# A change to a kernel

A Trainium2 kernel in Tile for eight cores. Each change is traced through the code before it is run; then its result is given, and at the end why.

## The inputs

From the reference program:

~~~python
kernel_name = 'mk_conv_seq_d1_conv_nchw512_be1c3b'
_drawn_inputs = setup_float32
def setup_float32(seed: int = 0):
    np.random.seed(seed)
    _w = jnp.asarray
    def _rec_inputs():
        import jax
        import jax.numpy as jnp
        _gk = jax.random.key(0)
        x = 7.22e-05 + 1 * jax.random.normal(jax.random.fold_in(_gk, 1), (16, 512, 32, 32), jnp.float32)
        return x
    x = _rec_inputs()
    def _L0_conv_setup():
        import jax, jax.numpy as jnp
        import numpy as np
        EPS_W = 0.0001
        EPS_PIX = 1e-08
        B_CONTRIB = 0.3
        def normalize_weight(w, eps=EPS_W):
            O = w.shape[0]
            fan_in = w.size // O
            wf = w.reshape(O, fan_in)
            n = jnp.linalg.norm(wf, axis=1, keepdims=True)
            alpha = np.float32(np.sqrt(1.0 / fan_in, dtype=np.float32))
            return (wf / (eps + alpha * n)).reshape(w.shape)
        def pixnorm(x, eps=EPS_PIX):
            return x / jnp.sqrt(jnp.mean(x * x, axis=-1, keepdims=True) + eps)
        key = jax.random.key(0)
        k1, k2, k3 = jax.random.split(key, 3)
        B, C, H, W = (16, 512, 32, 32)
        x = jax.random.normal(k1, (B, C, H, W), dtype=jnp.float32)
        w_proj = jax.random.normal(k2, (3 * C, C, 1, 1), dtype=jnp.float32)
        w_out = jax.random.normal(k3, (C, C, 1, 1), dtype=jnp.float32)
        return {'x': x, 'w_proj': w_proj, 'w_out': w_out}
    _L0_conv_all = _L0_conv_setup()
    _L0_conv_in = {k: v for k, v in _L0_conv_all.items() if k in ('w_proj', 'w_out', )}
    del _L0_conv_all
    return {
        "x": x,
        "L0_conv_w_proj": _L0_conv_in["w_proj"],
        "L0_conv_w_out": _L0_conv_in["w_out"],
    }
def setup_float32(seed=0):
    import zlib
    import numpy as np
    out = dict(_drawn_inputs(seed))
    spreads = {}
    factors = {}
    for name, (base, spread) in spreads.items():
        noise = np.random.default_rng([zlib.crc32(name.encode()), seed]).standard_normal(out[name].shape)
        drawn = base * np.exp(spread * noise) if base else spread * noise
        out[name] = jnp.asarray(drawn.astype(out[name].dtype))
    for name, factor in factors.items():
        out[name] = (out[name] * factor).astype(out[name].dtype)
    return out
def setup_inputs():
    return {k: jnp.asarray(v).astype(jnp.bfloat16) for k, v in setup_float32(0).items()}
~~~

## The kernel

This version passes the check below.

~~~python
import heapq
import math
from collections import deque
from concourse import mybir, bass
from concourse.libnrt import PhysicalAddress, get_dma_mask_from_physical, logical_to_physical_core_id
from concourse.masks import make_identity
BF = mybir.dt.bfloat16
F32 = mybir.dt.float32
ACT = mybir.ActivationFunctionType
ALU = mybir.AluOpType
ET = mybir.EngineType
AX = mybir.AxisListType
NB, CT, NP, NQ, N = 2, 4, 4, 4, 1024
WIN, NST, NMM = 2, 2, 4
EPS_W, EPS_PIX, B_C = 1e-4, 1e-8, 0.3
A_C = 1.0 - B_C
DIV = math.sqrt(A_C * A_C + B_C * B_C)
def input_shard_spec():
    return {"x": (("core_a", "core_b", "hbm"), None, None, None)}
def kernel(tc, ins, outs):
    nc = tc.nc
    x, wp, wo, out = ins["x"], ins["L0_conv_w_proj"], ins["L0_conv_w_out"], outs[0]
    PE, V, S, G = nc.tensor, nc.vector, nc.scalar, nc.gpsimd
    xv = x[:, :, :, :].rearrange("b (t p) h w -> b p t (h w)", p=128)
    ov = out[:, :, :, :].rearrange("b (t p) h w -> b t p (h w)", p=128)
    wpv = wp[:, :, :, :].rearrange("(p e t d) c u v -> e d p t (c u v)", p=NP, e=2, t=3, d=64)
    wov = wo[:, :, :, :].rearrange("(t p) c u v -> p t (c u v)", p=128)
    events = [(0, 0, 4, 0, 512), (0, 0, 4, 512, 512), (1, 0, 4, 0, 512), (1, 0, 4, 512, 256),
              (1, 0, 2, 768, 256), (1, 2, 2, 768, 256)]
    from contextlib import ExitStack
    with ExitStack() as es:
        pool = lambda name, bufs, **k: es.enter_context(tc.tile_pool(name=name, bufs=bufs, **k))
        cp = pool("const", 1)
        dp = pool("dram", 1, space=bass.MemoryType.DRAM)
        wk = pool("work", 3)
        qkp = pool("qk", 4)
        ppool = pool("probs", 5)
        ps_s = pool("ps_s", NST, space=bass.MemoryType.PSUM)
        ps_m = pool("ps_m", NMM, space=bass.MemoryType.PSUM)
        land = [dp.tile([7, nt, 128, nf], BF, name=f"land{i}") for i, (b, t0, nt, f0, nf) in enumerate(events)]
        ys = [cp.tile([128, nt, nf], BF, name=f"y{i}") for i, (b, t0, nt, f0, nf) in enumerate(events)]
        cc = es.enter_context(tc.collective(
            replica_groups=[list(range(8))], shared_outs=[l[:] for l in land], sems=len(events)))
        es.enter_context(tc.manual_schedule(engines={ET.PE, ET.Pool, ET.DVE, ET.Activation}))
        wr = cp.tile([128, NP, 3, 512], BF, name="wr")
        wor = cp.tile([128, CT, 512], BF, name="wor")
        xs = [cp.tile([128, CT, N], BF, name=f"x{b}") for b in range(NB)]
        for e, q in ((0, nc.sync), (1, nc.scalar)):
            q.dma_start(out=wr[e * 64:e * 64 + 64, 0], in_=wpv[e][:, 0])
        for f, q in ((0, nc.sync), (512, nc.scalar)):
            q.dma_start(out=xs[0][:, :, f:f + 512], in_=xv[0][:, :, f:f + 512])
        for p in range(1, NP):
            for e in range(2):
                nc.sync.dma_start(out=wr[e * 64:e * 64 + 64, p], in_=wpv[e][:, p])
        nc.sync.dma_start(out=wor[:], in_=wov)
        nc.sync.dma_start(out=xs[1][:], in_=xv[1])
        ident = cp.tile([128, 128], BF, name="ident")
        make_identity(nc, ident[:])
        epsc = cp.tile([128, 1], F32, name="epsc")
        G.memset(epsc[:], EPS_PIX)
        S.preload_act_table_set("natural_log_exp_and_others")
        ev, seq, free = [], [0], dict(PE=0.0, ACT=0.0, DVE=0.0, POOL=0.0)
        done, mm, nm = {}, [0.0] * NMM, [0]
        def push(t, chain):
            if chain:
                seq[0] += 1
                heapq.heappush(ev, (t, seq[0], chain))
        def drain_events(t):
            while ev and ev[0][0] <= t:
                t0, _, chain = heapq.heappop(ev)
                opts, mark = chain[0]
                if isinstance(opts, (int, float)):
                    e = t0 + opts
                else:
                    eng, dur, emit = min(opts, key=lambda o: max(t0, free[o[0]]) + o[1])
                    e = free[eng] = max(t0, free[eng]) + dur
                    emit()
                if mark is not None:
                    mark(e)
                push(e + 60, chain[1:])
        def dn(*name):
            return lambda e: done.__setitem__(name, e + 100)
        def fr(*name):
            k = nm[0] % NMM
            nm[0] += 1
            mm[k] = 1e17
            def mark(e):
                mm[k] = e + 60
                if name:
                    done[name] = e + 100
            return mark
        wnorm = cp.tile([128, 16], F32, name="wnorm")
        wscale = cp.tile([128, 16], F32, name="wscale")
        wT = [cp.tile([128, CT, 384], BF, name=f"wT{p}") for p in range(NP)]
        woT = [cp.tile([128, CT, 128], BF, name=f"woT{c}") for c in range(CT)]
        def w_prep(srcs, col, mul, names, t0):
            n, left, ws_ = len(srcs), [len(srcs)], wscale[:, col:col + len(srcs)]
            def square(i, act):
                sq = wk.tile([128, 512], BF, name="wsq")
                acc = wnorm[:, col + i:col + i + 1]
                if act:
                    S.activation(sq[:], srcs[i], ACT.Square, accum_out=acc)
                else:
                    V.scalar_tensor_tensor(out=sq[:], in0=srcs[i], scalar=1.0, in1=srcs[i], op0=ALU.mult, op1=ALU.mult,
                                           accum_out=acc)
            def root():
                S.activation(ws_, wnorm[:, col:col + n], ACT.Ln)
                S.activation(ws_, ws_, ACT.Exp, scale=0.5)
            def inv():
                V.tensor_scalar(ws_, ws_, EPS_W * math.sqrt(512.0), 1.0 / mul, op0=ALU.add, op1=ALU.mult)
                V.reciprocal(ws_, ws_)
            def scale(i):
                scaled[names[i]] = wk.tile([128, 512], BF, name="ws", bufs=6)
                V.tensor_scalar(scaled[names[i]][:], srcs[i], wscale[:, col + i:col + i + 1], None, op0=ALU.mult)
            def last(e):
                left[0] -= 1
                if not left[0]:
                    push(e + 60, [([("ACT", 200, root)], None), ([("DVE", 200, inv)], None)] +
                         [([("DVE", 260, lambda i=i: scale(i))], dn("s", *names[i])) for i in range(n)])
            for i in range(n):
                push(t0, [([("ACT", 620, lambda i=i: square(i, True)), ("DVE", 600, lambda i=i: square(i, False))], last)])
        scaled = {}
        def w_transpose(name, dst):
            pt = ps_m.tile([128, CT, 128], BF, name="pt", tag="mm")
            for c in range(CT):
                PE.transpose(pt[:, c, :], scaled[name][:, c * 128:c * 128 + 128], ident[:])
            return [([("DVE", 331, lambda: V.tensor_copy(dst, pt[:]))], fr(*name))]
        qkv = {}
        def qkv_proj(b, p, t):
            if t == 0:
                d = dict(
                    raw=wk.tile([128, 8, 384], BF, name="raw"), ve=qkp.tile([128, 8, 2, 65], BF, name="ve"),
                    qkT=qkp.tile([128, 2, N], BF, name="qkT"), ms=wk.tile([128, 8, 6], F32, name="ms"),
                    r=wk.tile([128, 8, 6], BF, name="r"), qkn=wk.tile([128, 8, 256], BF, name="qkn"))
                qkv[b, p] = d
                G.memset(d["ve"][:, :, :, 64:65], 1.0)
            d = qkv[b, p]
            raw, ms, r = d["raw"], d["ms"], d["r"]
            pm = ps_m.tile([128, 384], F32, name="pm", tag="mm")
            for c in range(CT):
                PE.matmul(pm[:], xs[b][:, c, t * 128:t * 128 + 128], wT[p][:, c, :], start=c == 0, stop=c == CT - 1)
            chain = [([("DVE", 465, lambda: V.tensor_copy(raw[:, t, :], pm[:])),
                       ("ACT", 500, lambda: S.copy(raw[:, t, :], pm[:]))], fr())]
            if t % 2:
                two = raw[:, t - 1:t + 1, :]
                sq = [None]
                def square(act):
                    sq[0] = wk.tile([128, 2, 384], BF, name="sq")
                    if act:
                        S.activation(sq[0][:], two, ACT.Square)
                    else:
                        G.tensor_tensor(sq[0][:], two, two, op=ALU.mult)
                chain.append(([("ACT", 750, lambda: square(True)), ("POOL", 1600, lambda: square(False))], None))
                chain.append(([("DVE", 865, lambda: V.tensor_reduce(
                    ms[:, t - 1:t + 1, :], sq[0][:].rearrange("p t (s d) -> p t s d", d=64), axis=AX.X, op=ALU.add))],
                    dn("R", b, p, t)))
            if t % 4 == 3:
                hs = slice(t - 3, t + 1)
                rw = raw[:, hs, :].rearrange("p t (s d) -> p t s d", d=64)
                def root():
                    ln = wk.tile([128, 4, 6], F32, name="ln")
                    S.activation(ln[:], ms[:, hs, :], ACT.Ln, bias=epsc[:, 0:1], scale=1.0 / 64)
                    S.activation(r[:, hs, :], ln[:], ACT.Exp, scale=-0.5)
                def qk_(eng):
                    eng.tensor_tensor(d["qkn"][:, hs, :].rearrange("p t (s d) -> p t s d", d=64), rw[:, :, 0:4, :],
                                      r[:, hs, 0:4].unsqueeze(3).to_broadcast([128, 4, 4, 64]), op=ALU.mult)
                def v_():
                    G.tensor_tensor(d["ve"][:, hs, :, 0:64], rw[:, :, 4:6, :],
                                    r[:, hs, 4:6].unsqueeze(3).to_broadcast([128, 4, 2, 64]), op=ALU.mult)
                chain.append(([("ACT", 400, root)], None))
                chain.append(([("POOL", 1900, lambda: qk_(G)), ("DVE", 1140, lambda: qk_(V))], dn("A", b, p, t)))
                chain.append(([("POOL", 1000, v_)], dn("V", b, p, t // 4)))
            return chain
        def qkv_transpose(b, p, h):
            d = qkv[b, p]
            pt = ps_m.tile([128, 2, 512], BF, name="pt", tag="mm")
            for s_ in range(2):
                for i in range(4):
                    PE.transpose(pt[:, s_, i * 128:i * 128 + 128], d["qkn"][:, h * 4 + i, s_ * 128:s_ * 128 + 128], ident[:])
            return [([("DVE", 600, lambda: V.tensor_copy(d["qkT"][:, :, h * 512:h * 512 + 512], pt[:])),
                  ("ACT", 960, lambda: S.copy(d["qkT"][:, :, h * 512:h * 512 + 512], pt[:]))], fr("T", b, p, h))]
        probs = {}
        def scores(u, jj):
            b, p, q = u
            if jj == 0:
                probs[u] = ppool.tile([128, 4, 2, 2, 256], BF, name="P")
            qkT = qkv[b, p]["qkT"]
            st = ps_s.tile([128, 2, 2, 256], F32, name="st")
            for k in range(2):
                j = 2 * jj + k
                for e in range(2):
                    sl = slice(e * 64, e * 64 + 64)
                    PE.matmul(st[:, e, k, :], qkT[sl, 1, j * 128:j * 128 + 128], qkT[sl, 0, q * 256:q * 256 + 256],
                              start=True, stop=True)
            return st
        def exps(u, jj, st):
            S.activation(probs[u][:, jj], st[:], ACT.Exp, scale=0.125)
        oall, oT = {}, {}
        def av(u):
            b, p, q = u
            P, ve = probs[u], qkv[b, p]["ve"]
            po = ps_m.tile([128, 2, 2, 65], F32, name="po", tag="mm")
            for e in range(2):
                for i in range(2):
                    for j in range(8):
                        PE.matmul(po[:, i, e, :], P[:, j // 2, e, j % 2, i * 128:i * 128 + 128], ve[:, j, e, :],
                                  start=j == 0, stop=j == 7)
            def norm():
                oall[u] = wk.tile([128, 2, 2, 64], BF, name="oall")
                rl = wk.tile([128, 2, 2], F32, name="rl")
                V.reciprocal(rl[:], po[:, :, :, 64])
                V.tensor_tensor(oall[u][:], po[:, :, :, 0:64], rl[:].unsqueeze(3).to_broadcast([128, 2, 2, 64]), op=ALU.mult)
            return [([("DVE", 450, norm)], fr("AV", u))]
        def o_transpose(u):
            b, p, q = u
            if (b, q) not in oT:
                oT[b, q] = cp.tile([128, NP, 256], BF, name=f"oT{b}_{q}")
            pt = ps_m.tile([128, 256], BF, name="pt", tag="mm")
            for i in range(2):
                PE.transpose(pt[:, i * 128:i * 128 + 128], oall[u][:, i].rearrange("p e d -> p (e d)"), ident[:])
            return [([("DVE", 200, lambda: V.tensor_copy(oT[b, q][:, p, :], pt[:])),
                  ("ACT", 350, lambda: S.copy(oT[b, q][:, p, :], pt[:]))], fr("OT", u))]
        def out_proj(b, q, ch):
            pm = ps_m.tile([128, 2, 256], F32, name="pm", tag="mm")
            for c in range(2):
                for p in range(NP):
                    PE.matmul(pm[:, c, :], woT[2 * ch + c][:, p, :], oT[b, q][:, p, :], start=p == 0, stop=p == NP - 1)
            for n, (eb, t0, nt, f0, nf) in enumerate(events):
                if eb == b and t0 <= 2 * ch < t0 + nt and f0 <= q * 256 < f0 + nf:
                    break
            dst = ys[n][:, 2 * ch - t0:2 * ch - t0 + 2, q * 256 - f0:q * 256 - f0 + 256]
            def res():
                V.scalar_tensor_tensor(out=dst, in0=xs[b][:, 2 * ch:2 * ch + 2, q * 256:q * 256 + 256], scalar=A_C / DIV,
                                       in1=pm[:], op0=ALU.mult, op1=ALU.add)
            chain = [([("DVE", 598, res)], fr("Y", b, q, ch))]
            if 2 * ch + 2 == t0 + nt and q * 256 + 256 == f0 + nf:
                chain.append(([("POOL", 500, lambda: send(n))], None))
                chain.append((10000 if n < 2 else 0, None))
                chain.append(([("POOL", 500, lambda: receive(n))], None))
            return chain
        first = [True]
        def send(n):
            b, t0, nt, f0, nf = events[n]
            y, ld, sem = ys[n], land[n], cc.sems[n]
            for arm in tc.SwitchCoreId([ET.Pool, ET.SP], n=128):
                r = arm.logical % 8
                if r == 0:
                    if first[0]:
                        cc.wait_entry_barrier(synchronizes=[ld[:]])
                    nc.sync.dma_start(out=ov[b, t0:t0 + nt, :, f0:f0 + nf].rearrange("t p f -> p t f"), in_=y[:])
                else:
                    pa = PhysicalAddress.from_phys(logical_to_physical_core_id(arm.logical - r, 0))
                    mask = get_dma_mask_from_physical(arm.pa.phys, pa.phys)
                    cc.remote_dma(ld[r - 1].rearrange("t p f -> p t f"), y[:], remote_sem=sem,
                                  pid=pa.pnc, routing_id=pa.rid, dma_engine_mask=mask)
            first[0] = False
        def receive(n):
            b, t0, nt, f0, nf = events[n]
            ld, sem = land[n], cc.sems[n]
            for arm in tc.SwitchCoreId([ET.Pool, ET.SP], n=128):
                if arm.logical % 8 == 0:
                    tot = 0
                    for rr in range(1, 8):
                        ph = logical_to_physical_core_id(arm.logical + rr, 0)
                        tot += get_dma_mask_from_physical(ph, arm.pa.phys).bit_count()
                    cc.wait_inc(sem, tot, acquire=[ld[:]])
                    for rr in range(1, 8):
                        nc.sync.dma_start(out=ov[2 * rr + b, t0:t0 + nt, :, f0:f0 + nf], in_=ld[rr - 1])
        units = [(0, p, q) for p in range(NP) for q in range(NQ)]
        units += [(1, p, q) for p in range(NP) for q in range(2)] + [(1, p, q) for q in range(2, NQ) for p in range(NP)]
        pos = {u: n for n, u in enumerate(units)}
        first_use = {}
        for n, (b, p, q) in enumerate(units):
            first_use.setdefault((b, p), n)
        work = []
        def add(urg, cost, needs, name, emit):
            work.append((urg, len(work), cost, needs, name, emit))
        for (b, p), n in first_use.items():
            if b == 0:
                for t in range(3):
                    add(n - 8.0, 264, [("s", "w", p, t)], ("w", p, t),
                        lambda p=p, t=t: w_transpose(("w", p, t), wT[p][:, :, t * 128:t * 128 + 128]))
            for t in range(8):
                add(n - 6 + 0.4 * t - 9 * (n == 0), 790, [("w", p, t) for t in range(3)], ("A", b, p, t),
                    lambda b=b, p=p, t=t: qkv_proj(b, p, t))
            for h in range(2):
                add(n - 2.5 - 9 * (n == 0), 528, [("A", b, p, 4 * h + 3)], ("T", b, p, h), lambda b=b, p=p, h=h: qkv_transpose(b, p, h))
        for c in range(CT):
            add(13, 264, [("s", "wo", c)], ("wo", c), lambda c=c: w_transpose(("wo", c), woT[c][:]))
        for n, u in enumerate(units):
            b, p, q = u
            add(n + 1.6, 1056, [("P", u), ("V", b, p, 0), ("V", b, p, 1)], ("AV", u), lambda u=u: av(u))
            add(n + 2.6, 132, [("AV", u)], ("OT", u), lambda u=u: o_transpose(u))
        for b in range(NB):
            for q in range(NQ):
                last = max(pos[b, p, q] for p in range(NP))
                for ch in range(2):
                    add(last + 3.2, 1050,
                        [("OT", (b, p, q)) for p in range(NP)] + [("wo", c) for c in range(2 * ch, 2 * ch + 2)],
                        ("Y", b, q, ch), lambda b=b, q=q, ch=ch: out_proj(b, q, ch))
        work.sort(key=lambda w: w[:2])
        st_free, ns = [0.0] * NST, 0
        tiles = deque((u, jj) for u in units for jj in range(4))
        for p, t0 in enumerate((3500.0, 9000.0, 22000.0, 40000.0)):
            w_prep([wr[:, p, t_, :] for t_ in range(3)], 3 * p, 1.0, [("w", p, t_) for t_ in range(3)], t0)
        w_prep([wor[:, c, :] for c in range(CT)], 12, B_C / DIV, [("wo", c) for c in range(CT)], 55000.0)
        t = 5000.0
        HOR, SLACK, BAL = 9.0, 1600.0, 10000.0
        while work or tiles:
            drain_events(t)
            cur = pos[tiles[0][0]] if tiles else 99
            def start(need):
                return max([done.get(z, 1e18) for z in need], default=0.0)
            def pick(t, cur):
                if mm[nm[0] % NMM] <= t:
                    for i, w in enumerate(work):
                        if w[0] > cur + HOR:
                            break
                        if start(w[3]) <= t:
                            return i
                return None
            if tiles:
                n, tl = 0, list(tiles)[:WIN]
                for i, (u, jj) in enumerate(tl):
                    b, p, q = u
                    need = [("T", b, p, 0), ("T", b, p, 1)]
                    if jj == 0 and pos[u] >= 5:
                        need.append(("AV", units[pos[u] - 5]))
                    if start(need) <= t and st_free[(ns + i) % NST] <= t + 108:
                        n += 1
                    else:
                        break
                hungry = free["ACT"] - t < SLACK
                rem = sum(w[2] for w in work) + (263 + 108) * len(tiles)
                want = min(len(tl), WIN if rem > 904 * len(tiles) + BAL else 1)
                if n >= want and (hungry or pick(t, cur) is None):
                    t += 108
                    sts = []
                    for i in range(n):
                        u, jj = tiles.popleft()
                        print("MODEL", 4, t, "S", u, jj, flush=True)
                        sts.append((u, jj, scores(u, jj)))
                        t += 263
                        s0 = max(free["ACT"], t + 150)
                        free["ACT"] = s0 + 904
                        st_free[ns % NST] = free["ACT"] + 100
                        ns += 1
                        if jj == 3:
                            done["P", u] = free["ACT"] + 150
                    for s_ in sts:
                        exps(*s_)
                    t += 108
                    continue
            best = pick(t, cur)
            if best is None:
                t += 25
                if t > 1e6:
                    raise RuntimeError(f"no work can start: {[w[4] for w in work[:8]]} {tiles}")
                continue
            urg, _, cost, needs, name, emit = work.pop(best)
            print("MODEL", dict(w=4, wo=4, A=4, T=8, AV=32, OT=2, Y=8)[name[0]], t, name, flush=True)
            t += cost
            push(t + 60, emit())
        drain_events(1e9)
~~~

## The check

Each version is built for the chip and then run in the instruction-level simulator with its race detector on. The run must end, and the outputs must be finite and agree with the reference within bounds. A version can fail by a data race, a semaphore race, a deadlock, NaN or inf, wrong values, a read of memory that it has not written, or a refusal by the build. The simulator fills memory that was never written with NaN and refuses most reads of bytes that still belong to an earlier tile. Tile gives a tile its slot at its first write; tiles of one tag take their slots in the order in which the code first writes them, while other ready work may be reordered; a deadlock over slots is found when the kernel is built.

## Change 1, to the kernel above

~~~diff
--- before.py
+++ after.py
@@ -25,7 +25,7 @@
     ov = out[:, :, :, :].rearrange("b (t p) h w -> b t p (h w)", p=128)
     wpv = wp[:, :, :, :].rearrange("(p e t d) c u v -> e d p t (c u v)", p=NP, e=2, t=3, d=64)
     wov = wo[:, :, :, :].rearrange("(t p) c u v -> p t (c u v)", p=128)
-    events = [(0, 0, 4, 0, 512), (0, 0, 4, 512, 512), (1, 0, 4, 0, 512), (1, 0, 4, 512, 256),
+    events = [(0, 0, 4, 0, 512), (0, 0, 4, 512, 512), (1, 0, 4, 0, 256), (1, 0, 4, 256, 256), (1, 0, 4, 512, 256),
               (1, 0, 2, 768, 256), (1, 2, 2, 768, 256)]
     from contextlib import ExitStack
     with ExitStack() as es:
@@ -235,7 +235,7 @@
             chain = [([("DVE", 598, res)], fr("Y", b, q, ch))]
             if 2 * ch + 2 == t0 + nt and q * 256 + 256 == f0 + nf:
                 chain.append(([("POOL", 500, lambda: send(n))], None))
-                chain.append((10000 if n < 2 else 0, None))
+                chain.append((10000 if n < 2 else 6000 if n < 5 else 0, None))
                 chain.append(([("POOL", 500, lambda: receive(n))], None))
             return chain
         first = [True]
@@ -267,7 +267,8 @@
                     for rr in range(1, 8):
                         nc.sync.dma_start(out=ov[2 * rr + b, t0:t0 + nt, :, f0:f0 + nf], in_=ld[rr - 1])
         units = [(0, p, q) for p in range(NP) for q in range(NQ)]
-        units += [(1, p, q) for p in range(NP) for q in range(2)] + [(1, p, q) for q in range(2, NQ) for p in range(NP)]
+        units = units[:12] + [(0, 3, 0), (0, 3, 1), (1, 0, 0), (0, 3, 2), (1, 1, 0), (0, 3, 3), (1, 0, 1), (1, 2, 0), (1, 3, 0)]
+        units += [(1, p, 1) for p in range(1, NP)] + [(1, p, q) for q in range(2, NQ) for p in range(NP)]
         pos = {u: n for n, u in enumerate(units)}
         first_use = {}
         for n, (b, p, q) in enumerate(units):
@@ -301,11 +302,11 @@
         work.sort(key=lambda w: w[:2])
         st_free, ns = [0.0] * NST, 0
         tiles = deque((u, jj) for u in units for jj in range(4))
-        for p, t0 in enumerate((3500.0, 9000.0, 22000.0, 40000.0)):
+        for p, t0 in enumerate((3500.0, 7000.0, 22000.0, 40000.0)):
             w_prep([wr[:, p, t_, :] for t_ in range(3)], 3 * p, 1.0, [("w", p, t_) for t_ in range(3)], t0)
         w_prep([wor[:, c, :] for c in range(CT)], 12, B_C / DIV, [("wo", c) for c in range(CT)], 55000.0)
         t = 5000.0
-        HOR, SLACK, BAL = 9.0, 1600.0, 10000.0
+        HOR, SLACK, BAL = 9.0, 1600.0, 5000.0
         while work or tiles:
             drain_events(t)
             cur = pos[tiles[0][0]] if tiles else 99
~~~

### Trace

1. Hunks in order.
 - `events`: old event 2 (b=1, columns 0 to 511) becomes two of 256 columns. There are seven events, so seven `land`, `ys` and `sems`.
 - `chain.append((10000 if n < 2 else 6000 if n < 5 else 0, None))`: the modelled delay before `receive`.
 - `units`: b=0, p=3 is interleaved with b=1. This moves `pos`, `first_use` and the urgencies of the units that change place.
 - `w_prep` for p=1 starts at 7000; `BAL` is 5000. Both affect emission order and engine choices only.

2. Events. For b=1, q=0, ch=1: event 2 has `f0+nf`=256 and `t0+nt`=4, so send(2) fires. q=1 matches event 3 at 512, q=2 event 4 at 768; the last column range keeps two events, at ch=0 and ch=1. `dst` for q=1 starts at 256-256=0 in a `[128,4,256]` tile, in bounds. `ys` totals the same bytes, since 512 columns become 256+256. `sems=len(events)` gives each event its own semaphore, and each wait's total sums the seven masks. This closes.

3. The delay and `BAL` change model times and, through them, emission order and engine choices. `wait_inc` with `acquire=[ld[:]]` still precedes the reads of `ld`. Closed.

4. Count of `units`: 12 + 9 + 3 + 8 = 32. b=1 q=0 occurs for p=0,1,2,3 at 14, 16, 19, 20; (1,0,1) at 18, then (1,1..3,1) at 21 to 23. No duplicate, none missing. The `probs` gate uses `units[pos[u] - 5]`, matching `ppool` with 5 slots in the new order. Closed.

5. `qkp = pool("qk", 4)` holds `ve` and `qkT` per (b,p). First uses: (0,0..3) at 0, 4, 8, 12; (1,0..3) at 14, 16, 19, 20. Generation k takes the slot of k-4, so (1,3) needs (0,3) released. Is (0,3) released in time? Its last reader is `av((0,3,3))`, unit 17, urgency 17+1.6=18.6. The first write of (1,3) is `G.memset(d["ve"][:, :, :, 64:65], 1.0)` in `qkv_proj` t=0, urgency 20-6=14.

6. Other generations: (1,0) at 8 against AV(0,0,3) at 4.6; (1,1) at 10 against AV(0,1,3) at 8.6; (1,2) at 13 against AV(0,2,3) at 12.6. These sort after the release. Only (1,3) is inverted, by 4.6.
 In the passing order, (1,3) started at 22, urgency 16, against AV(0,3,3) at 16.6. That was an inversion too, but a short one: A(1,3,0) and A(1,3,1) at 16.4 come before it. The new gap admits A(1,3,0) through A(1,3,7), 14 to 16.8.

7. Can `pick` delay A(1,3,0)? It takes the first ready entry in sorted order. `needs` for A holds only `("w", p, t)`, transposed for p=3 long before, since those weights are needed at unit 12. So A(1,3,0) is always taken before AV(0,3,3). No condition consults the `qk` slots.

8. What follows on Pool? `manual_schedule` names PE, Pool, DVE and Activation, so emitted order is each engine's order. The Trainium skill's PSUM page states strict FIFO for GpSimd, DVE and ACT queues. The memset sits on Pool until AV(0,3,3) has run on PE.
 After A(1,3,0) and before AV(0,3,3), PE still has A(1,2,3..7) (14.2 to 15.8) and A(1,3,1..7): twelve projections, each using a slot of `ps_m`, which has `NMM`=4.

9. Does any of these need Pool? Squares of those pairs choose `("ACT", 750, ...)` or `("POOL", 1600, ...)`. Pool wins when ACT's modelled backlog exceeds Pool's by more than 850. Tiles are issued while `free["ACT"] - t < SLACK`=1600, each adding 904, so through units 16 to 18 backlog often stands between 1600 and 3400. The model charges nothing for the blocked memset, so Pool looks available.
 A square put on Pool behind the memset holds the DVE `tensor_reduce` reading `sq[0]`. DVE then holds later `pm` copies and AV norms; four `ps_m` tiles fill; PE stops before AV(0,3,3). The same arises if `qk_(G)` for (1,2) lands on Pool, because T(1,2) at 16.5 precedes 18.6 on PE.

10. Could every square pick ACT and every `qk_` pick DVE? While scores stall for T(1,2), ACT is idle and would win. Then only `v_` would queue on Pool, and its reader AV(1,2,·) comes after 18.6. That escape exists, but needs all six pairs and the half-blocks to avoid Pool. The exact model times are not computed here.

11. `qkT` has the same slot turn: its first write for (1,3) is the copy after T(1,3), urgency 17.5, also before 18.6. That copy sits on DVE or ACT and waits for unit 17's scores, and those read (0,3)'s `qkT`. These scores can already be out by then, so `ve` is the tighter case.

12. Forecast: the event split is sound. The fault is the `ve` slot: memset(1,3) waits for AV(0,3,3), while PE's earlier work very probably waits for Pool work behind that memset. The cycle over slots would be found at the build, so deadlock is expected, with a modest chance that engine choices avoid it.

Verdict before the run: it deadlocks (chance of passing: 22 in 100).

### Result

The version deadlocked.

~~~text
concourse.bass_interp.DeadlockException: Deadlock detected!
Tile ve_1778 (needed by I-1783, InstMemset from kernel.py::136) is waiting for a slot of tag 've' (without tag= or offset=, a tile's tag is its name) of pool 'qk' (bufs=4); all of that tag's slots are held by ve_1229, ve_1615, ve_305, ve_967.
Tile st_1939 (needed by I-1940, InstMatmult from kernel.py::193) is waiting for a slot of tag 'st' (without tag= or offset=, a tile's tag is its name) of pool 'ps_s' (bufs=2); all of that tag's slots are held by st_1876, st_1881.
If the tiles on a line above must be live at the same time, raise bufs= for their tag or give some of them another tag.
Core 0, ins I-1860, InstTensorTensor from kernel.py::152 deadlocked waiting for instruction I-1783, InstMemset from kernel.py::136 to start in instruction I-1860
Core 0, ins I-1873, InstActivation from kernel.py::150 deadlocked waiting for instruction I-1860, InstTensorTensor from kernel.py::152 to start in instruction I-1873
Core 0, ins I-1874, InstTensorReduce from kernel.py::154 deadlocked waiting for instruction I-1860, InstTensorTensor from kernel.py::152 to complete in instruction I-1874
Core 0, ins I-1886, InstActivation from kernel.py::197 deadlocked waiting for instruction I-1873, InstActivation from kernel.py::150 to start in instruction I-1886
Core 0, ins I-1887, InstActivation from kernel.py::197 deadlocked waiting for instruction I-1886, InstActivation from kernel.py::197 to start in instruction I-1887
Core 0, ins I-1888, InstTensorCopy from kernel.py::142 deadlocked waiting for instruction I-1874, InstTensorReduce from kernel.py::154 to start in instruction I-1888
Core 0, ins I-1892, InstTensorReduce from kernel.py::154 deadlocked waiting for instruction I-1873, InstActivation from kernel.py::150 to complete in instruction I-1892
Core 0, ins I-1892, InstTensorReduce from kernel.py::154 deadlocked waiting for instruction I-1888, InstTensorCopy from kernel.py::142 to start in instruction I-1892
[cut]
~~~

## Trying a fix

Steps 5 to 9 found this fault: ve_1778, needed by memset I-1783 of line 136, likely pair (1,3), finds four slots held. Pool square I-1860 waits behind it, reduce I-1874 waits for that square, and copy I-1888 waits behind the reduce. More `qk` slots remove the wait for both `ve` and `qkT`.

~~~diff
--- before.py
+++ after.py
@@ -34,5 +34,5 @@
         dp = pool("dram", 1, space=bass.MemoryType.DRAM)
         wk = pool("work", 3)
-        qkp = pool("qk", 4)
+        qkp = pool("qk", 6)
         ppool = pool("probs", 5)
         ps_s = pool("ps_s", NST, space=bass.MemoryType.PSUM)
~~~

With six slots, pair (1,3) takes the turn of (0,1), whose last AV has urgency 8.6 against 14 for the memset; (1,2) follows (0,0). The same holds for `qkT`. Two more slots cost 2 x (2080 + 4096) = 12352 bytes per partition, about 207700 in all against roughly 212992, so space is tight but should suffice. Other three-slot tags turn over after readers already emitted. A hidden order fault remains the smaller risk. Chance of passing: 79 in 100.

The patched version passed the check.

The pass confirms that two more `qk` slots remove the deadlock; the patched version was not run on a chip. It cures the fault for the check and keeps the change whole, giving up 12352 bytes per partition by the forecast's sum. Whether five slots would do, and whether slots turn over strictly six pairs back, is not shown. No hunk ran alone, and the pairs behind the tile names stay inferred.

## Why change 1 failed

The check's rule decides: a tile takes its slot at its first write, and `manual_schedule` keeps later Pool work behind that write. `pick` never looks at `qk` slots, so nothing in it keeps the write behind the last reader: `units` moves both through the urgencies. In the passing kernel (1,3) began at position 22, urgency 16 against 16.6 for `AV(0,3,3)`: an inversion too, but a narrow one. Its emitted order is not printed.

On a chip. The build stops while the instructions are being ordered, so no program exists and nothing reaches a chip.

The trace in hindsight. The trace's forecast was right; steps 5 to 9 decided it, by comparing urgency 14 with 18.6 and by the Pool work behind the memset.
- Step 9, "four `ps_m` tiles fill; PE stops": the printed PE stop is I-1940, waiting for `st` in `ps_s`, behind the exps. The step missed the way there: the ACT square I-1873 (line 150) waits for the Pool square I-1860 to start, since both first write a tile of tag `sq` and such writes keep code order, and the exps I-1886 and I-1887 wait behind I-1873 on ACT. So a square that picks ACT is held too.
- Step 10, "all six pairs": seven pairs end in the twelve projections, three of (1,2) and four of (1,3).
- Step 10, "only `v_` would queue on Pool": `send` and `receive` are Pool chains too, and `Y(0,1,1)` has urgency 16.2.

Step 5's slot of k-4 is a guess, and so is step 6's use of sorting as emission order: `pick` skips entries not ready and looks 9 ahead. The first result settles step 10's doubt: a square did go to Pool behind the memset. The patched version leaves all these orders as they are and passes, so the number of slots was what lacked.

To carry over. When a change reorders units under a manual schedule, count the tiles of each tag live at each new first write, and check that the last reader of the slot it needs does not wait, through any engine's order or any tag's order of first writes, for work that queues behind that write. A reader emitted after the write is no fault by itself: the passing kernel has that too.
